# Weight-load layout in DRAM and the sync-queue waits and address computation around weight loads and output stores

A Trainium2 kernel in raw Bass, reviewed for correctness before it was run.

## The reference

~~~python
import numpy as np
import jax
import jax.numpy as jnp
def _softmax(x, axis=-1):
    return jax.nn.softmax(x, axis=axis)
def _gelu(x):
    return jax.nn.gelu(x, approximate=True)
def _silu(x):
    return jax.nn.silu(x)
def _sigmoid(x):
    return jax.nn.sigmoid(x)
def _layernorm(x, axis=-1, eps=1e-05):
    m = jnp.mean(x, axis=axis, keepdims=True)
    v = jnp.var(x, axis=axis, keepdims=True)
    return (x - m) / jnp.sqrt(v + eps)
def _scatter_add(tgt, idx, src, axis=0):
    return tgt.at[idx].add(src)
def _segment_sum(src, seg, n):
    return jax.ops.segment_sum(src, seg, n)
kernel_name = 'mk_adaln_d1_jaxref_r8_e5762d'
def setup_inputs(seed: int=0):
    np.random.seed(seed)
    _w = jnp.asarray
    def _L0_attn_setup():
        import jax, jax.numpy as jnp
        import numpy as np
        D_MODEL = 128
        N_LAYER = 4
        EXPAND = 2
        HEADDIM = 32
        D_STATE = 128
        D_CONV = 4
        NGROUPS = 1
        D_INNER = EXPAND * D_MODEL
        NHEADS = D_INNER // HEADDIM
        CONV_DIM = D_INNER + 2 * NGROUPS * D_STATE
        D_IN_PROJ = 2 * D_INNER + 2 * NGROUPS * D_STATE + NHEADS
        BATCH, SEQLEN = (4, 256)
        def _rmsnorm(x, w, eps=1e-05):
            return x * jax.lax.rsqrt(jnp.mean(x * x, axis=-1, keepdims=True) + eps) * w
        def _mamba2_layer(h, Wi, cw, cb, dtb, Alog, Dh, gw, Wo):
            B, L, _ = h.shape
            zxbcdt = h @ Wi
            z, xBC, dt = jnp.split(zxbcdt, [D_INNER, D_INNER + CONV_DIM], axis=-1)
            xp = jnp.pad(xBC, ((0, 0), (D_CONV - 1, 0), (0, 0)))
            conv = cb + sum((xp[:, k:k + L, :] * cw[:, k] for k in range(D_CONV)))
            xBC = jax.nn.silu(conv)
            xs, Bm, Cm = jnp.split(xBC, [D_INNER, D_INNER + D_STATE], axis=-1)
            xs = xs.reshape(B, L, NHEADS, HEADDIM)
            dt = jax.nn.softplus(dt + dtb)
            A = -jnp.exp(Alog)
            dA = jnp.exp(dt * A)
            dtx = dt[..., None] * xs
            def step(hs, inp):
                dA_t, dtx_t, B_t, C_t = inp
                hs = hs * dA_t[:, :, None, None] + dtx_t[..., None] * B_t[:, None, None, :]
                y = jnp.einsum('bhpn,bn->bhp', hs, C_t)
                return (hs, y)
            h0 = jnp.zeros((B, NHEADS, HEADDIM, D_STATE), h.dtype)
            _, ys = jax.lax.scan(step, h0, (dA.swapaxes(0, 1), dtx.swapaxes(0, 1), Bm.swapaxes(0, 1), Cm.swapaxes(0, 1)))
            y = ys.swapaxes(0, 1) + Dh[None, None, :, None] * xs
            y = y.reshape(B, L, D_INNER)
            y = _rmsnorm(y * jax.nn.silu(z), gw)
            return y @ Wo
        key = jax.random.key(seed)
        ks = jax.random.split(key, 8)
        x = jax.random.normal(ks[0], (BATCH, SEQLEN, D_MODEL), jnp.float32)
        s_in = 1.0 / np.sqrt(D_MODEL)
        s_out = 1.0 / np.sqrt(D_INNER)
        W_in = jax.random.normal(ks[1], (N_LAYER, D_MODEL, D_IN_PROJ), jnp.float32) * s_in
        conv_w = jax.random.normal(ks[2], (N_LAYER, CONV_DIM, D_CONV), jnp.float32) * 0.5
        conv_b = jnp.zeros((N_LAYER, CONV_DIM), jnp.float32)
        dt = jax.random.uniform(ks[3], (N_LAYER, NHEADS), jnp.float32, 0.001, 0.1)
        dt_bias = jnp.log(jnp.expm1(dt))
        A_log = jnp.log(jax.random.uniform(ks[4], (N_LAYER, NHEADS), jnp.float32, 1.0, 16.0))
        D = jnp.ones((N_LAYER, NHEADS), jnp.float32)
        gate_norm_w = jnp.ones((N_LAYER, D_INNER), jnp.float32)
        W_out = jax.random.normal(ks[5], (N_LAYER, D_INNER, D_MODEL), jnp.float32) * s_out
        block_norm_w = jnp.ones((N_LAYER, D_MODEL), jnp.float32)
        final_norm_w = jnp.ones((D_MODEL,), jnp.float32)
        return dict(x=x, W_in=W_in, conv_w=conv_w, conv_b=conv_b, dt_bias=dt_bias, A_log=A_log, D=D, gate_norm_w=gate_norm_w, W_out=W_out, block_norm_w=block_norm_w, final_norm_w=final_norm_w)
    _L0_attn_in = _L0_attn_setup()
    def _L0_ffn_setup():
        import jax, jax.numpy as jnp
        import numpy as np
        D, H, O, E, TOPK = (128, 512, 128, 8, 2)
        B, S = (4, 128)
        key = jax.random.key(seed)
        ks = jax.random.split(key, 12)
        std = 0.02
        return {'hidden_states': jax.random.normal(ks[0], (B, S, D), dtype=jnp.float32), 'norm_weight': jnp.ones((D,), dtype=jnp.float32), 'router_w': jax.random.normal(ks[1], (E, D), dtype=jnp.float32) * std, 'sw1': jax.random.normal(ks[2], (D, H), dtype=jnp.float32) * (1.0 / np.sqrt(D)), 'sb1': jnp.zeros((H,), dtype=jnp.float32), 'sw2': jax.random.normal(ks[3], (H, O), dtype=jnp.float32) * (1.0 / np.sqrt(H)), 'sb2': jnp.zeros((O,), dtype=jnp.float32), 'ew1': jax.random.normal(ks[4], (E, D, H), dtype=jnp.float32) * (1.0 / np.sqrt(D)), 'eb1': jnp.zeros((E, H), dtype=jnp.float32), 'ew2': jax.random.normal(ks[5], (E, H, O), dtype=jnp.float32) * (1.0 / np.sqrt(H)), 'eb2': jnp.zeros((E, O), dtype=jnp.float32)}
    _L0_ffn_in = _L0_ffn_setup()
    _L0_c = _w((lambda *s: np.random.randn(*s).astype(np.float32) * 0.05)(8, 128))
    _L0_wmod = _w((lambda *s: np.random.randn(*s).astype(np.float32) * 0.05)(128, 6 * 128) * 128 ** (-0.5))
    _d = {'L0_attn_x': _L0_attn_in['x'], 'L0_attn_W_in': _L0_attn_in['W_in'], 'L0_attn_conv_w': _L0_attn_in['conv_w'], 'L0_attn_conv_b': _L0_attn_in['conv_b'], 'L0_attn_dt_bias': _L0_attn_in['dt_bias'], 'L0_attn_A_log': _L0_attn_in['A_log'], 'L0_attn_D': _L0_attn_in['D'], 'L0_attn_gate_norm_w': _L0_attn_in['gate_norm_w'], 'L0_attn_W_out': _L0_attn_in['W_out'], 'L0_attn_block_norm_w': _L0_attn_in['block_norm_w'], 'L0_attn_final_norm_w': _L0_attn_in['final_norm_w'], 'L0_ffn_norm_weight': _L0_ffn_in['norm_weight'], 'L0_ffn_router_w': _L0_ffn_in['router_w'], 'L0_ffn_sw1': _L0_ffn_in['sw1'], 'L0_ffn_sb1': _L0_ffn_in['sb1'], 'L0_ffn_sw2': _L0_ffn_in['sw2'], 'L0_ffn_sb2': _L0_ffn_in['sb2'], 'L0_ffn_ew1': _L0_ffn_in['ew1'], 'L0_ffn_eb1': _L0_ffn_in['eb1'], 'L0_ffn_ew2': _L0_ffn_in['ew2'], 'L0_ffn_eb2': _L0_ffn_in['eb2'], 'L0_c': _L0_c, 'L0_wmod': _L0_wmod}
    _x0 = _d['L0_attn_x']
    _d['L0_attn_x'] = jax.random.normal(jax.random.fold_in(jax.random.key(seed), 1), (8, 512, 128), dtype=_x0.dtype)
    del _x0
    return _d
def reference(L0_attn_x, L0_attn_W_in, L0_attn_conv_w, L0_attn_conv_b, L0_attn_dt_bias, L0_attn_A_log, L0_attn_D, L0_attn_gate_norm_w, L0_attn_W_out, L0_attn_block_norm_w, L0_attn_final_norm_w, L0_ffn_norm_weight, L0_ffn_router_w, L0_ffn_sw1, L0_ffn_sb1, L0_ffn_sw2, L0_ffn_sb2, L0_ffn_ew1, L0_ffn_eb1, L0_ffn_ew2, L0_ffn_eb2, L0_c, L0_wmod):
    def _L0_attn_ref(x, W_in, conv_w, conv_b, dt_bias, A_log, D, gate_norm_w, W_out, block_norm_w, final_norm_w):
        import jax, jax.numpy as jnp
        import numpy as np
        D_MODEL = 128
        N_LAYER = 4
        EXPAND = 2
        HEADDIM = 32
        D_STATE = 128
        D_CONV = 4
        NGROUPS = 1
        D_INNER = EXPAND * D_MODEL
        NHEADS = D_INNER // HEADDIM
        CONV_DIM = D_INNER + 2 * NGROUPS * D_STATE
        D_IN_PROJ = 2 * D_INNER + 2 * NGROUPS * D_STATE + NHEADS
        BATCH, SEQLEN = (4, 256)
        def _rmsnorm(x, w, eps=1e-05):
            return x * jax.lax.rsqrt(jnp.mean(x * x, axis=-1, keepdims=True) + eps) * w
        def _mamba2_layer(h, Wi, cw, cb, dtb, Alog, Dh, gw, Wo):
            B, L, _ = h.shape
            zxbcdt = h @ Wi
            z, xBC, dt = jnp.split(zxbcdt, [D_INNER, D_INNER + CONV_DIM], axis=-1)
            xp = jnp.pad(xBC, ((0, 0), (D_CONV - 1, 0), (0, 0)))
            conv = cb + sum((xp[:, k:k + L, :] * cw[:, k] for k in range(D_CONV)))
            xBC = jax.nn.silu(conv)
            xs, Bm, Cm = jnp.split(xBC, [D_INNER, D_INNER + D_STATE], axis=-1)
            xs = xs.reshape(B, L, NHEADS, HEADDIM)
            dt = jax.nn.softplus(dt + dtb)
            A = -jnp.exp(Alog)
            dA = jnp.exp(dt * A)
            dtx = dt[..., None] * xs
            def step(hs, inp):
                dA_t, dtx_t, B_t, C_t = inp
                hs = hs * dA_t[:, :, None, None] + dtx_t[..., None] * B_t[:, None, None, :]
                y = jnp.einsum('bhpn,bn->bhp', hs, C_t)
                return (hs, y)
            h0 = jnp.zeros((B, NHEADS, HEADDIM, D_STATE), h.dtype)
            _, ys = jax.lax.scan(step, h0, (dA.swapaxes(0, 1), dtx.swapaxes(0, 1), Bm.swapaxes(0, 1), Cm.swapaxes(0, 1)))
            y = ys.swapaxes(0, 1) + Dh[None, None, :, None] * xs
            y = y.reshape(B, L, D_INNER)
            y = _rmsnorm(y * jax.nn.silu(z), gw)
            return y @ Wo
        h = x
        for l in range(N_LAYER):
            h = h + _mamba2_layer(_rmsnorm(h, block_norm_w[l]), W_in[l], conv_w[l], conv_b[l], dt_bias[l], A_log[l], D[l], gate_norm_w[l], W_out[l])
        return _rmsnorm(h, final_norm_w)
    def _L0_ffn_ref(hidden_states, norm_weight, router_w, sw1, sb1, sw2, sb2, ew1, eb1, ew2, eb2):
        import jax, jax.numpy as jnp
        import numpy as np
        D, H, O, E, TOPK = (128, 512, 128, 8, 2)
        B, S = (4, 128)
        b, s, d = hidden_states.shape
        var = jnp.mean(jnp.square(hidden_states), axis=-1, keepdims=True)
        normed = hidden_states * jax.lax.rsqrt(var + 1e-08) * norm_weight
        shared = jnp.maximum(normed @ sw1 + sb1, 0.0) @ sw2 + sb2
        flat = normed.reshape(-1, d)
        T = flat.shape[0]
        probs = jax.nn.sigmoid(flat @ router_w.T)
        scores, idx = jax.lax.top_k(probs, TOPK)
        w = scores / (jnp.sum(scores, axis=-1, keepdims=True) + 1e-06)
        comb = jnp.zeros((T, E), dtype=flat.dtype)
        comb = comb.at[jnp.arange(T)[:, None], idx].add(w)
        h = jnp.maximum(jnp.einsum('td,edh->teh', flat, ew1) + eb1[None, :, :], 0.0)
        eo = jnp.einsum('teh,eho->teo', h, ew2) + eb2[None, :, :]
        routed = jnp.einsum('teo,te->to', eo, comb)
        return shared + routed.reshape(b, s, -1)
    x = L0_attn_x
    mod = (_silu(L0_c) @ L0_wmod).reshape(L0_c.shape[0], 6, 1, -1)
    sa, ca, ga, sb, cb, gb = (mod[:, 0], mod[:, 1], mod[:, 2], mod[:, 3], mod[:, 4], mod[:, 5])
    ga = (2 * (ga >= 0) - 1) * jnp.maximum(jnp.abs(ga), 0.25)
    gb = (2 * (gb >= 0) - 1) * jnp.maximum(jnp.abs(gb), 0.25)
    h = _layernorm(x, axis=-1) * (1 + ca) + sa
    x = x + ga * _L0_attn_ref(h, L0_attn_W_in, L0_attn_conv_w, L0_attn_conv_b, L0_attn_dt_bias, L0_attn_A_log, L0_attn_D, L0_attn_gate_norm_w, L0_attn_W_out, L0_attn_block_norm_w, L0_attn_final_norm_w)
    h = _layernorm(x, axis=-1) * (1 + cb) + sb
    x = x + gb * _L0_ffn_ref(h, L0_ffn_norm_weight, L0_ffn_router_w, L0_ffn_sw1, L0_ffn_sb1, L0_ffn_sw2, L0_ffn_sb2, L0_ffn_ew1, L0_ffn_eb1, L0_ffn_ew2, L0_ffn_eb2)
    return x
_drawn_inputs = setup_inputs
def setup_inputs(seed=0):
    import zlib
    import numpy as np
    out = dict(_drawn_inputs(seed))
    spreads = {'L0_attn_conv_b': (0.0, 0.1),
     'L0_attn_D': (1.0, 0.2),
     'L0_attn_gate_norm_w': (1.0, 0.2),
     'L0_attn_block_norm_w': (1.0, 0.2),
     'L0_attn_final_norm_w': (1.0, 0.2),
     'L0_ffn_norm_weight': (1.0, 0.2),
     'L0_ffn_sb1': (0.0, 0.462),
     'L0_ffn_sb2': (0.0, 0.302),
     'L0_ffn_eb1': (0.0, 0.686),
     'L0_ffn_eb2': (0.0, 0.48)}
    factors = {}
    for name, (base, spread) in spreads.items():
        noise = np.random.default_rng([zlib.crc32(name.encode()), seed]).standard_normal(out[name].shape)
        drawn = base * np.exp(spread * noise) if base else spread * noise
        out[name] = jnp.asarray(drawn.astype(out[name].dtype))
    for name, factor in factors.items():
        out[name] = (out[name] * factor).astype(out[name].dtype)
    return out
~~~

## The kernel before

This version passed the check below.

Parts that the change does not touch are left out, as marked.

~~~python
import concourse.bass as bass
from concourse import mybir
from contextlib import ExitStack
F32 = mybir.dt.float32
BF16 = mybir.dt.bfloat16
F32R = mybir.dt.float32r
ACT = mybir.ActivationFunctionType
ALU = mybir.AluOpType
AX = mybir.AxisListType
P = 128
NB, L, DM = 8, 512, 128
NL, DI, NH, HD, DS = 4, 256, 8, 32, 128
CH = 128
NC = L // CH
NE, HE = 8, 512
STEPS = NL * NB
EXPLN = "natural_log_exp_and_others"
C_WDT, C_BNW, C_CW, C_CB, C_DTB, C_NA, C_D, C_GW = 0, 32, 33, 49, 53, 54, 55, 57
NPAR = 60
NX = NE + 1
HT = HE // P
F_B1, F_B2, F_NW, F_FW, F_RW = 0, NX * HT, NX * HT + NX, NX * HT + NX + 1, NX * HT + NX + 2
NPAR2 = F_RW + NE
K_ID, K_ONE, K_MASK, K_SEL, K_SELX = 0, 128, 256, 768, 1792
K_SELD, K_M1, K_M2, K_EPS5, K_EPS8, K_TRI = 2048, 2080, 2081, 2082, 2083, 2084
NCST = K_TRI + 64
W_COL = [DI, DI + P, 2 * DI, 2 * DI + DS, 0, P]
SILU_TURN = [2, 3, 0, 1, 4, 5]
X0, X1, TB, TC = 0, 1, 2, 3
def wait(eng, sem, value):
    if isinstance(value, int) and value <= 0:
        return
    eng.wait_ge(sem, value)
def build(nc, x, w_in, w_out, par, cst, c_t, wmod, par2, w1, w2, out):
    ctx = ExitStack()
    with ctx:
        scope = [ctx]
        def sb(name, cols, dt=F32, parts=P):
            return scope[0].enter_context(nc.sbuf_tensor(name, [parts, cols], dt))
        def sem(name):
            return ctx.enter_context(nc.semaphore(name))
        bank = [ctx.enter_context(nc.psum_tensor(f"bank{i}", [P, 512], F32)) for i in range(8)]
        h = sb("h", NB * L)
        xT = sb("xT", NB * L)
        PAR = sb("PAR", NL * NPAR)
        CST = sb("CST", NCST)
        MOD = sb("MOD", 48)
# ... lines 48 to 57 left out
        RAW = [sb(f"RAW{w}", NX * HE) for w in range(2)]
        scope[0] = ExitStack()
        WA = [sb(f"WA{t}", P) for t in range(6)]
        WDT = sb("WDT", 32)
        WO_raw, WO = sb("WO_raw", 2 * DM), sb("WO", 2 * DM)
        sqh, lnm, rB, hn = sb("sqh", L), sb("lnm", L), sb("rB", L), sb("hn", L)
        cv = [sb(f"cv{t}", L) for t in range(4)]
# ... lines 65 to 75 left out
        E = [sb(f"E{g}", 512) for g in range(2)]
        M = [sb(f"M{g}", 512) for g in range(2)]
        S = [None] + [sb(f"S{c}", DI) for c in range(1, NC)]
# ... lines 79 to 87 left out
        xn = sb("xn", 2 * L)
        cT, cS, wm = sb("cT", NB), sb("cS", NB), sb("wm", 6 * DM)
        gsg = sb("gsg", 16)
        scope[0].close()
        scope[0] = ctx
        WH = [sb(f"WH{w}", NX * HE, F32R) for w in range(2)]
        WL = [sb(f"WL{w}", NX * HE, F32R) for w in range(2)]
        nH, nL = sb("nH", 2 * L, F32R), sb("nL", 2 * L, F32R)
        hr = [RAW[0][:, t * L:(t + 1) * L] for t in range(HT)]
        hH = [sb(f"hH{t}", L, F32R) for t in range(HT)]
        hL = [sb(f"hL{t}", L, F32R) for t in range(HT)]
        sqf, lnf, rf, nT = sb("sqf", L), sb("lnf", L), sb("rf", L), sb("nT", L)
        pr, prx, rnk, pm, cmb, cr = [sb(n, 32) for n in ("pr", "prx", "rnk", "pm", "cmb", "cr")]
        cgt, ceq = sb("cgt", 256), sb("ceq", 256)
        csum = sb("csum", 4)
        C3 = sb("C3", P, BF16)
        CT = sb("CT", L, BF16, parts=32)
        eb, ec, acc, fo, ob = [RAW[1][:, t * L:(t + 1) * L] for t in range(5)]
        gaf = sb("gaf", NB)
        s_cst, s_x, s_par, s_mod = sem("cst_in"), sem("x_in"), sem("par_in"), sem("mod_in")
        const_v, const_p = sem("const_v"), sem("const_p")
        bn_v, rstd_a, xn_v, xt_mm, xt_ev = sem("bn_v"), sem("rstd_a"), sem("xn_v"), sem("xt_mm"), sem("xt_ev")
        cs_a, mod_mm, mod_v = sem("cs_a"), sem("mod_mm"), sem("mod_v")
        wa = [sem(f"wa{t}") for t in range(6)]
        s_wo, p4_in = sem("wo_in"), sem("p4_in")
        wdt_a, hup, sqh_a, ms_mm, rb_a, hn_v = sem("wdt_a"), sem("hup"), sem("sqh_a"), sem("ms_mm"), sem("rb_a"), sem("hn_v")
        dt_mm, pj_mm, tap_v, silu_a, dtc_v, dta_a, tr_mm = sem("dt_mm"), sem("pj_mm"), sem("tap_v"), sem("silu_a"), sem("dtc_v"), sem("dta_a"), sem("tr_mm")
        g_mm, t_mm, t_ev, d_mm, e_a, m_v, y_mm = sem("g_mm"), sem("t_mm"), sem("t_ev"), sem("d_mm"), sem("e_a"), sem("m_v"), sem("y_mm")
        px_p, st_mm, s_v, e2_mm, e2_a, yi_mm = sem("px_p"), sem("st_mm"), sem("s_v"), sem("e2_mm"), sem("e2_a"), sem("yi_mm")
        dx_v, fin_v, fin_p, wos_a = sem("dx_v"), sem("fin_v"), sem("fin_p"), sem("wos_a")
        sq_a, ss_mm, ry_a, out_mm, o_v = sem("sq_a"), sem("ss_mm"), sem("ry_a"), sem("out_mm"), sem("o_v")
        s_ffw, s_out = sem("ffw_in"), sem("out_done")
        wh_a, wl_v, c3_v = sem("wh_a"), sem("wl_v"), sem("c3_v")
        pa, pv, pm_mm = sem("prep_a"), sem("prep_v"), sem("prep_mm")
        u_mm, r_a, r_v, hi_a, lo_v, dn_mm = sem("u_mm"), sem("r_a"), sem("r_v"), sem("hi_a"), sem("lo_v"), sem("dn_mm")
        cb_mm, eo_a, ec_v, acc_p, fo_v, ft_mm, ob_a = [sem(n) for n in ("cb_mm", "eo_a", "ec_v", "acc_p", "fo_v", "ft_mm", "ob_a")]
        def steps(eng, body):
            body(0, A=True, B=False, C=False, N=True)
            body(1, A=True, B=True, C=False, N=True)
            body(2, A=True, B=True, C=True, N=True)
            with eng.Fori(3, STEPS - 1) as k:
                body(k, A=True, B=True, C=True, N=True)
            body(STEPS - 1, A=True, B=True, C=True, N=False)
            body(STEPS, A=False, B=True, C=True, N=False)
            body(STEPS + 1, A=False, B=False, C=True, N=False)
        def blocks(eng, body):
            body(0, prep=True)
            with eng.Fori(1, NB - 1) as b:
                body(b, prep=True)
            body(NB - 1, prep=False)
        block = ctx.enter_context(nc.Block())
        @block.sync
        def _(sp):
            sp.dma_start(CST[:, :], cst).then_inc(s_cst, 16)
            for q in range(4):
                sp.dma_start(xin[:, q * 1024:(q + 1) * 1024].rearrange("p (n d) -> p n d", d=DM),
                             x[q * 1024:(q + 1) * 1024, :].rearrange("(n p) d -> p n d", p=P)).then_inc(s_x, 16)
            sp.dma_start(cT[:, :], c_t).then_inc(s_mod, 16)
            sp.dma_start(wm[:, :], wmod).then_inc(s_mod, 16)
            sp.dma_start(PAR[:, :], par).then_inc(s_par, 16)
            for t in range(6):
                sp.dma_start(WA[t][:, :], w_in[0, :, W_COL[t]:W_COL[t] + P]).then_inc(wa[t], 16)
            sp.dma_start(PAR2[:, :], par2).then_inc(s_ffw, 16)
            for w, src in enumerate((w1, w2)):
                sp.dma_start(RAW[w][:, :], src).then_inc(s_ffw, 16)
            def body(k, A, B, C, N):
                if B:
                    j = k - 1
                    lj = sp.snap(j // NB)
                    wait(sp, wos_a, 2 * j)
                    sp.wait_ge(s_par, 16)
                    sp.dma_start(WO_raw[:, :].rearrange("p (t n) -> p t n", t=2),
                                 w_out[lj, :, :].rearrange("(t p) n -> p t n", p=P)).then_inc(s_wo, 16)
                if N:
                    ln = sp.snap((k + 1) // NB)
                for t in range(6):
                    if N:
                        wait(sp, pj_mm, 6 * k + t + 1)
                        sp.wait_ge(s_par, 16)
                        sp.dma_start(WA[t][:, :], w_in[ln, :, W_COL[t]:W_COL[t] + P]).then_inc(wa[t], 16)
                if A:
                    wait(sp, dtc_v, 11 * k + 9)
                    wait(sp, e2_mm, 2 * k)
                    for c in range(NC):
                        sp.dma_start(P4[:, c * CH:(c + 1) * CH], p2[32 * c:32 * c + 32, :]).then_inc(p4_in, 16)
            steps(sp, body)
            def store(b):
                sp.wait_ge(ob_a, b + 1)
                sp.wait_ge(s_ffw, 48)
                sp.dma_start(out[bass.ds(b * L, L), :].rearrange("(s p) d -> p s d", p=P),
                             ob.rearrange("p (s d) -> p s d", s=4)).then_inc(s_out, 16)
            store(0)
            with sp.Fori(1, NB) as b:
                store(b)
            sp.wait_ge(s_out, 16 * NB)
        @block.tensor
        def _(pe):
            mm = nc.tensor.matmul
            pe.wait_ge(cs_a, 1)
            pe.wait_ge(s_mod, 32)
            for i in range(6):
                ins = mm(bank[4][:, 8 * i:8 * i + 8], wm[:, i * DM:(i + 1) * DM], cS[:, :], start=True, stop=True)
            ins.then_inc(mod_mm, 1)
            pe.wait_ge(s_cst, 16)
            def turn_input(b):
                for half, free in enumerate((hup, xt_ev)):
                    wait(pe, xn_v, 3 * b + 2 + half)
                    wait(pe, free, b)
                    for n in range(4):
                        ins = nc.tensor.transpose(bank[half][:, n * P:(n + 1) * P],
                                                  xn[:, half * L + n * P:half * L + (n + 1) * P], ident)
                    ins.then_inc(xt_mm, 1)
            turn_input(0)
            with pe.Fori(1, NB) as b:
                turn_input(b)
            def body(k, A, B, C, N):
                j, i2 = k - 1, k - 2
                if A:
                    wait(pe, hn_v, k + 1)
                    wait(pe, wdt_a, k + 1)
                    wait(pe, dta_a, 6 * k)
                    for c in range(NC):
                        ins = mm(bank[4][32 * c:32 * c + 32, 0:CH], WDT[:, :], hn[:, c * CH:(c + 1) * CH],
                                 start=True, stop=True, tile_position=(0, 32 * c))
                    ins.then_inc(dt_mm, 1)
                def project(t):
                    wait(pe, wa[t], 16 * (k + 1))
                    if t < 2:
                        wait(pe, silu_a, 6 * k - 1 + t)
                    else:
                        wait(pe, tap_v, 16 * k + 4 * (t - 1))
                    mm(bank[t % 2][:, :], WA[t][:, :], hn[:, :], start=True, stop=True).then_inc(pj_mm, 1)
                if A:
                    project(0)
                    project(1)
                if C:
                    wait(pe, sq_a, 2 * (i2 + 1))
                    wait(pe, fin_v, 4 * (i2 + 1))
                    mm(bank[3][:, :], mean256[:, :], sqy[0][:, :], start=True, stop=False)
                    mm(bank[3][:, :], mean256[:, :], sqy[1][:, :], start=False, stop=True).then_inc(ss_mm, 1)
                    wait(pe, wos_a, 2 * (i2 + 1))
                    mm(bank[2][:, :], WO[:, 0:DM], y2[0][:, :], start=True, stop=False)
                    mm(bank[2][:, :], WO[:, DM:2 * DM], y2[1][:, :], start=False, stop=True).then_inc(out_mm, 1)
                def turn(c):
                    if c == 0:
# ... lines 233 to 312 left out
                if B:
                    wait(pe, m_v, 8 * j + 8)
                    mm(bank[5][:, 128:512], selxb[0:32, 0:P], P4[:, 128:512], start=True, stop=True).then_inc(e2_mm, 1)
                    wait(pe, s_v, 5 * j + 5)
                    for t in range(2):
# ... lines 318 to 328 left out
                if B:
                    wait(pe, e2_a, 2 * j + 1)
                    mm(bank[5][:, 128:512], selxb[0:32, P:2 * P], P4[:, 128:512], start=True, stop=True).then_inc(e2_mm, 1)
                if A:
                    wait(pe, dta_a, 6 * k + 5)
# ... lines 334 to 372 left out
            NEXT = {4: square_mean, 11: mean, 16: variance, 24: square_mean_2, 29: logits}
            OWN = {2: turn_weights}
# ... lines 375 to 379 left out
                    ep = (e - 1) % NX
                    for t in range(HT):
                        if e == 0 and t == 0:
                            wait(pe, pv, 25 * b + 7)
                            wait(pe, pa, 11 * b + 10)
                        if first and t == 0:
                            wait(pe, wl_v, 2 * e + 1)
                        if t < HT - 1:
                            wait(pe, r_a, 3 * q - 2 + t)
                        else:
                            wait(pe, r_v, q)
                        w = slice(e * HE + t * P, e * HE + (t + 1) * P)
                        nh = nH[:, bass.ds((b % 2) * L, L)]
                        nl = nL[:, bass.ds((b % 2) * L, L)]
                        mm(bank[t][:, :], WH[0][:, w], nh, start=True, stop=False)
                        mm(bank[t][:, :], WH[0][:, w], nl, start=False, stop=False)
                        mm(bank[t][:, :], WL[0][:, w], nh, start=False, stop=True).then_inc(u_mm, 1)
                        if down:
                            down_product(q - 1, ep, t, first)
                        if prep and HT * e + t in NEXT:
                            NEXT[HT * e + t](b + 1)
                        if HT * e + t in OWN:
                            OWN[HT * e + t](b)
                    if down and ep > 0:
                        wait(pe, ec_v, b * NE - 1 if e == 0 else b * NE + ep - 1)
                        if ep == 1:
                            wait(pe, pv, 25 * b + 25)
                            wait(pe, ob_a, b)
                        mm(bank[6][:, :], selb[0:32, (ep - 1) * P:ep * P], CT[:, :],
                           start=True, stop=True).then_inc(cb_mm, 1)
                    if e == 1 and not first:
                        turn_out(b - 1)
            def down_product(q, e, t, first):
                if t == 0:
                    wait(pe, eo_a, q if e == 0 else q - 1)
                    if first:
                        wait(pe, wl_v, 2 * e + 2)
                wait(pe, lo_v, HT * q + t + 1)
                wait(pe, hi_a, HT * q + t + 1)
                w = slice(e * HE + t * P, e * HE + (t + 1) * P)
                dst = bank[4 + e % 2]
                mm(dst[:, :], WH[1][:, w], hH[t][:, :], start=(t == 0), stop=False)
                mm(dst[:, :], WH[1][:, w], hL[t][:, :], start=False, stop=False)
                mm(dst[:, :], WL[1][:, w], hH[t][:, :], start=False, stop=(t == HT - 1)).then_inc(dn_mm, 1)
            def turn_out(b):
                wait(pe, fo_v, b + 1)
                wait(pe, ec_v, NE * (b + 1))
                for c in range(4):
                    ins = nc.tensor.transpose(bank[6][:, c * P:(c + 1) * P], fo[:, c * P:(c + 1) * P], ident)
                ins.then_inc(ft_mm, 1)
            for piece in NEXT.values():
                piece(0)
            blocks(pe, body_ff)
            for t in range(HT):
                down_product(NB * NX - 1, NX - 1, t, False)
            wait(pe, ec_v, NB * NE - 1)
            mm(bank[6][:, :], selb[0:32, (NE - 1) * P:NE * P], CT[:, :],
               start=True, stop=True).then_inc(cb_mm, 1)
            turn_out(NB - 1)
        @block.scalar
        def _(act):
            f = nc.scalar.activation
            act.wait_ge(s_mod, 32)
            f(cS[:, :], cT[:, :], ACT.Silu).then_inc(cs_a, 1)
            nc.scalar.preload_act_table_set(EXPLN)
            act.wait_ge(s_par, 16)
            act.wait_ge(s_cst, 16)
            na = PAR[:, :].rearrange("p (l n) -> p l n", n=NPAR)[:, :, C_NA]
            f(na, na, ACT.Exp).then_inc(rstd_a, 1)
            act.wait_ge(bn_v, 64)
            f(lnv[:, :], mv[:, :].rearrange("p (n two) -> p n two", two=2)[:, :, 1], ACT.Ln, bias=eps5).then_inc(rstd_a, 1)
            act.wait_ge(rstd_a, 2)
            f(rstd[:, :], lnv[:, :], ACT.Exp, scale=-0.5).then_inc(rstd_a, 1)
            act.wait_ge(mod_v, 6)
            with act.Fori(0, NB) as b:
                hb = act.snap(b * L)
                act.wait_ge(xt_mm, 2 * b + 1)
                f(h[:, bass.ds(hb, L)], bank[0][:, :], ACT.Identity, scale=MOD[:, bass.ds(b + 8, 1)],
                  bias=MOD[:, bass.ds(b, 1)]).then_inc(hup, 1)
                act.wait_ge(xt_mm, 2 * b + 2)
                f(xT[:, bass.ds(hb, L)], bank[1][:, :], ACT.Copy).then_inc(xt_ev, 1)
            def norm_square(n):
                wait(act, dt_mm, n)
                f(WDT[:, :], PAR[:, bass.ds(n // NB * NPAR + C_WDT, 32)], ACT.Copy).then_inc(wdt_a, 1)
                wait(act, hup, n + 1)
                wait(act, ms_mm, n)
                f(sqh[:, :], h[:, bass.ds(n % NB * L, L)], ACT.Square).then_inc(sqh_a, 1)
            def norm_root(n):
                wait(act, ms_mm, n + 1)
                wait(act, hn_v, n)
                f(lnm[:, :], bank[5][:, :], ACT.Ln, bias=eps5).then_inc(rb_a, 1)
                wait(act, rb_a, 2 * n + 1)
                f(rB[:, :], lnm[:, :], ACT.Exp, scale=-0.5).then_inc(rb_a, 1)
            def body(k, A, B, C, N):
                j, i2 = k - 1, k - 2
                if C:
                    for t in range(2):
                        wait(act, fin_p, 4 * i2 + 2 + 2 * t)
                        wait(act, ss_mm, i2)
                        f(sqy[t][:, :], y2[t][:, :], ACT.Square).then_inc(sq_a, 1)
                nc.scalar.preload_act_table_set(EXPLN)
# ... lines 481 to 509 left out
                if B:
                    for i in range(4, 6):
                        decay_exp(i)
                    wait(act, s_wo, 16 * (j + 1))
                    wait(act, out_mm, j)
                    gw = act.snap(j // NB * NPAR + C_GW)
                    for t in range(2):
                        f(WO[:, t * DM:(t + 1) * DM], WO_raw[:, t * DM:(t + 1) * DM], ACT.Copy,
                          scale=PAR[:, bass.ds(gw + t, 1)]).then_inc(wos_a, 1)
                    for i in range(6, 8):
# ... lines 520 to 522 left out
                if B:
                    wait(act, e2_mm, 2 * j + 1)
                    wait(act, fin_v, 4 * j)
                    f(E2[0][:, :], bank[5][:, 128:512], ACT.Exp).then_inc(e2_a, 1)
# ... lines 527 to 530 left out
                if B:
                    wait(act, e2_mm, 2 * j + 2)
                    f(E2[1][:, :], bank[5][:, 128:512], ACT.Exp).then_inc(e2_a, 1)
                if A:
# ... lines 535 to 555 left out
            steps(act, body)
            act.wait_ge(s_ffw, 48)
            act.wait_ge(hup, NB + STEPS)
            act.wait_ge(fin_v, 4 * STEPS)
# ... lines 560 to 590 left out
            NEXT = {2: square_h, 6: root_h, 14: square_x, 18: root_x, 22: square_m, 26: root_m, 28: halve, 31: exp_logits}
# ... lines 592 to 638 left out
        def _(dve):
            tt, ts, stt = nc.vector.tensor_tensor, nc.vector.tensor_scalar, nc.vector.scalar_tensor_tensor
            cp = nc.vector.tensor_copy
            nc.vector.memset(mean128[:, :], 1.0 / DM).then_inc(const_v, 1)
            nc.vector.memset(mean256[:, :], 1.0 / DI).then_inc(const_v, 1)
            nc.vector.memset(ones_row[:, :], 1.0).then_inc(const_v, 1)
# ... lines 645 to 651 left out
            dve.wait_ge(s_x, 64)
            with dve.Fori(0, 32) as n:
                nc.vector.bn_stats(bst[:, bass.ds(n * 6, 6)], xin[:, bass.ds(n * P, P)]).then_inc(bn_v, 1)
            dve.wait_ge(bn_v, 32)
# ... lines 656 to 675 left out
            def normalise(b):
                xb = xin[:, bass.ds(b * L, L)]
                xnv = xn[:, 0:L].rearrange("p (n d) -> p n d", d=DM)
                mean = mv[:, bass.ds(b * 8, 8)].rearrange("p (n two) -> p n two", two=2)[:, :, 0:1].to_broadcast([P, 4, DM])
                rs = rstd[:, bass.ds(b * 4, 4)].unsqueeze(2).to_broadcast([P, 4, DM])
                wait(dve, xt_mm, 2 * b)
                tt(xnv, xb.rearrange("p (n d) -> p n d", d=DM), mean, ALU.subtract).then_inc(xn_v, 1)
                wait(dve, xn_v, 3 * b + 1)
                tt(xnv, xnv, rs, ALU.mult).then_inc(xn_v, 1)
                cp(xn[:, L:2 * L], xb).then_inc(xn_v, 1)
            normalise(0)
            with dve.Fori(1, NB) as b:
                normalise(b)
            def body(k, A, B, C, N):
                j, i2 = k - 1, k - 2
                if A:
                    pk = dve.snap(k // NB * NPAR)
                    wait(dve, dt_mm, k + 1)
                    ts(u[:, :], bank[4][:, 0:CH], PAR[:, bass.ds(pk + C_DTB, 1)], None, ALU.add).then_inc(dtc_v, 1)
                def convolve(t):
                    cw = pk + C_CW + 4 * t
                    wait(dve, pj_mm, 6 * k + t + 1)
                    wait(dve, silu_a, 6 * (k - 1) + SILU_TURN[t] + 1)
                    src = bank[t % 2]
                    ts(cv[t][:, :], src[:, :], PAR[:, bass.ds(cw + 3, 1)], PAR[:, bass.ds(pk + C_CB + t, 1)],
                       ALU.mult, ALU.add).then_inc(tap_v, 1)
                    for s in range(1, 4):
                        wait(dve, tap_v, 16 * k + 4 * t + s)
                        stt(out=cv[t][:, s:L], in0=src[:, 0:L - s], scalar=PAR[:, bass.ds(cw + 3 - s, 1)],
                            in1=cv[t][:, s:L], op0=ALU.mult, op1=ALU.add).then_inc(tap_v, 1)
                def apply_decay(i):
# ... lines 707 to 724 left out
                if B:
                    pj = dve.snap(j // NB * NPAR)
                    for t in range(2):
                        wait(dve, silu_a, 6 * j + 3 + t)
# ... lines 729 to 756 left out
                    cp(p1[:, :], r1[:, :]).then_inc(dtc_v, 1)
                    convolve(3)
                    wait(dve, dtc_v, 11 * k + 7)
                    stt(out=r2[:, :], in0=p1[:, :], scalar=CST[:, K_M2:K_M2 + 1], in1=r1[:, :],
                        op0=ALU.mult, op1=ALU.add).then_inc(dtc_v, 1)
                if B:
                    apply_decay(4)
                if A:
                    wait(dve, dtc_v, 11 * k + 8)
                    wait(dve, p4_in, 64 * k)
                    cp(p2[:, :], r2[:, :]).then_inc(dtc_v, 1)
                if B:
                    apply_decay(5)
                if A:
                    wait(dve, dta_a, 6 * k + 4)
                    tt(wdec[:, :], dt_[:, :], ecs[:, :], ALU.mult).then_inc(dtc_v, 1)
                    wait(dve, dtc_v, 11 * k + 9)
                    ts(spend[:, :], CST[:, K_SELD:K_SELD + 32], p2[:, CH - 1:CH], None, ALU.mult).then_inc(dtc_v, 1)
                if B:
                    apply_decay(6)
                    apply_decay(7)
                    wait(dve, st_mm, 2 * j + 1)
                    wait(dve, yi_mm, 2 * j)
                    cp(S[1][:, :], bank[4][:, 0:DI]).then_inc(s_v, 1)
                    for c in range(2, NC):
                        wait(dve, s_v, 5 * j + 2 * c - 3)
                        tt(stmp[:, :].rearrange("p (h d) -> p h d", h=NH), S[c - 1][:, :].rearrange("p (h d) -> p h d", h=NH),
                           dec[:, (c - 1) * NH:c * NH].unsqueeze(2).to_broadcast([P, NH, HD]), ALU.mult).then_inc(s_v, 1)
                        wait(dve, s_v, 5 * j + 2 * c - 2)
                        if c == 3:
                            wait(dve, st_mm, 2 * j + 2)
                        new = bank[4][:, DI:2 * DI] if c == 2 else bank[4][:, 0:DI]
                        tt(S[c][:, :], stmp[:, :], new, ALU.add).then_inc(s_v, 1)
                    for t in range(2):
                        if t == 0:
                            wait(dve, y_mm, 4 * j + 4)
                        wait(dve, dx_v, 2 * j + 1 + t)
                        tt(yt[t][:, :], yt[t][:, :], bank[6 + t][:, :], ALU.add).then_inc(fin_v, 1)
                        wait(dve, yi_mm, 2 * j + 1 + t)
                        wait(dve, e2_a, 2 * j + 1 + t)
                        tt(ti[t][:, :], bank[2 + t][:, 128:512], E2[t][:, :], ALU.mult).then_inc(fin_v, 1)
                if N:
                    norm_apply(k + 1)
            def norm_apply(n):
                wait(dve, rb_a, 2 * n + 2)
                wait(dve, pj_mm, 6 * n)
                stt(out=hn[:, :], in0=h[:, bass.ds(n % NB * L, L)], scalar=PAR[:, bass.ds(n // NB * NPAR + C_BNW, 1)],
                    in1=rB[:, :], op0=ALU.mult, op1=ALU.mult).then_inc(hn_v, 1)
            norm_apply(0)
            steps(dve, body)
            dve.wait_ge(hup, NB + STEPS)
            tt(gaf[:, :], MOD[:, 16:24], PAR2[:, F_FW:F_FW + 1].to_broadcast([P, NB]), ALU.mult).then_inc(c3_v, 1)
            nc.vector.memset(C3[:, :], 0.0).then_inc(c3_v, 1)
            dve.wait_ge(c3_v, 2)
            def v(ins, n=0, own=None):
                ins.then_inc(pv, 1)
                if own:
                    wait(dve, pv, 25 * n + own)
            def four(t):
                return t[:, :].rearrange("p (s e) -> p s e", s=4)
            def pairs(t):
                return t[:, :].rearrange("p (s e f) -> p s e f", s=4, e=NE)
            def add_mamba(n):
                xb = xT[:, bass.ds(n * L, L)]
                wait(dve, pa, 11 * n + 3)
                wait(dve, pv, 25 * n - 18)
                v(stt(out=nT[:, :], in0=h[:, bass.ds(n * L, L)], scalar=gaf[:, bass.ds(n, 1)], in1=rf[:, :],
                      op0=ALU.mult, op1=ALU.mult), n, 1)
                v(tt(xb, nT[:, :], xb, ALU.add), n, 2)
            def centre(n):
                wait(dve, pm_mm, 6 * n + 2)
                v(tt(nT[:, :], xT[:, bass.ds(n * L, L)], bank[7][:, :], ALU.subtract))
            def modulate(n):
                wait(dve, pa, 11 * n + 6)
                v(tt(nT[:, :], nT[:, :], rf[:, :], ALU.mult), n, 4)
                v(ts(nT[:, :], nT[:, :], MOD[:, bass.ds(n + 32, 1)], MOD[:, bass.ds(n + 24, 1)], ALU.mult, ALU.add))
            def scale(n):
                wait(dve, pa, 11 * n + 9)
                v(stt(out=nT[:, :], in0=nT[:, :], scalar=PAR2[:, F_NW:F_NW + 1], in1=rf[:, :], op0=ALU.mult, op1=ALU.mult))
            def halve(n):
                par = bass.ds((n % 2) * L, L)
                wait(dve, pa, 11 * n + 10)
                v(tt(nL[:, par], nT[:, :], nH[:, par].bitcast(F32), ALU.subtract))
            def sigmoid(n):
                wait(dve, pa, 11 * n + 11)
                v(ts(prx[:, :], pr[:, :], 1.0, None, ALU.add), n, 8)
                v(nc.vector.reciprocal(pm[:, :], prx[:, :]), n, 9)
            def rank(n):
                inner, outer = four(pm).unsqueeze(2).to_broadcast([P, 4, NE, NE]), four(pm).unsqueeze(3).to_broadcast([P, 4, NE, NE])
                tri = CST[:, K_TRI:K_TRI + 64].rearrange("p (e f) -> p e f", e=NE).unsqueeze(1).to_broadcast([P, 4, NE, NE])
                v(tt(pairs(cgt), inner, outer, ALU.is_gt))
                v(tt(pairs(ceq), inner, outer, ALU.is_equal), n, 11)
                v(tt(pairs(ceq), pairs(ceq), tri, ALU.mult), n, 12)
                v(tt(cgt[:, :], cgt[:, :], ceq[:, :], ALU.add), n, 13)
                v(nc.vector.tensor_reduce(rnk[:, :], cgt[:, :].rearrange("p (q f) -> p q f", f=NE), AX.X, ALU.add), n, 14)
            def routing(n):
                v(stt(out=pm[:, :], in0=rnk[:, :], scalar=1.5, in1=pm[:, :], op0=ALU.is_lt, op1=ALU.mult), n, 15)
                v(nc.vector.tensor_reduce(csum[:, :], four(pm), AX.X, ALU.add), n, 16)
                v(ts(csum[:, :], csum[:, :], 1e-6, None, ALU.add), n, 17)
                v(nc.vector.reciprocal(csum[:, :], csum[:, :]), n, 18)
                v(tt(four(cmb), four(pm), csum[:, :].unsqueeze(2).to_broadcast([P, 4, NE]), ALU.mult), n, 19)
# ... lines 858 to 869 left out
            NEXT = {8: add_mamba, 12: centre, 20: modulate, 27: scale, 29: halve, 32: sigmoid, 33: rank, 34: routing, 35: parts}
            OWN = {4: weights_in}
# ... lines 872 to 921 left out
        def _(pool):
# ... lines 923 to 956 left out
            for e in range(1, NX):
                add_expert(e, 0)
            with pool.Fori(1, NB) as b:
                for e in range(1, NX):
                    add_expert(NE * b + e, b)
def constants():
    import numpy as np
    c = np.zeros((P, NCST), np.float32)
    p, t = np.arange(P)[:, None], np.arange(P)[None, :]
    c[:, K_ID:K_ID + P] = p == t
    c[:, K_ONE:K_ONE + P] = 1.0
    c[:, K_MASK:K_MASK + 512] = np.tile(np.where(t >= p, 0.0, -1e30), (1, 4))
    row, head = p % 32, p % 8
    used = row < 24
    c[:, K_SEL:K_SEL + 1024] = used & (head == np.arange(1024)[None, :] // P)
    c[:, K_SELX:K_SELX + 256] = used & (head == np.arange(256)[None, :] // HD)
    q = np.arange(32)[None, :]
    c[:, K_SELD:K_SELD + 32] = used & (head == q % 8) & (p // 32 == q // 8)
    c[:, K_M1] = -(row[:, 0] >= 8).astype(np.float32)
    c[:, K_M2] = -(row[:, 0] >= 16).astype(np.float32)
    c[:, K_EPS5], c[:, K_EPS8] = 1e-5, 1e-8
    e = np.arange(64)[None, :]
    c[:, K_TRI:K_TRI + 64] = (e % 8) < (e // 8)
    return c
def parameters(v):
    import numpy as np
    out = np.zeros((P, NL, NPAR), np.float32)
    w_dt = v["L0_attn_W_in"][:, :, 768:776]
    for part in range(3):
        out[:, :, C_WDT + 8 * part:C_WDT + 8 * part + 8] = w_dt.transpose(1, 0, 2)
        for c in range(NC):
            q = 32 * c + 8 * part
            out[q:q + 8, :, C_DTB] = v["L0_attn_dt_bias"].T
            out[q:q + 8, :, C_NA] = v["L0_attn_A_log"].T
    out[:, :, C_BNW] = v["L0_attn_block_norm_w"].T
    cw = v["L0_attn_conv_w"].reshape(NL, 4, P, 4)
    out[:, :, C_CW:C_CW + 16] = cw.transpose(2, 0, 1, 3).reshape(P, NL, 16)
    out[:, :, C_CB:C_CB + 4] = v["L0_attn_conv_b"].reshape(NL, 4, P).transpose(2, 0, 1)
    out[:, :, C_D:C_D + 2] = np.repeat(v["L0_attn_D"], HD, axis=1).reshape(NL, 2, P).transpose(2, 0, 1)
    out[:, :, C_GW:C_GW + 2] = v["L0_attn_gate_norm_w"].reshape(NL, 2, P).transpose(2, 0, 1)
    return out.reshape(P, NL * NPAR)
def feed_forward(v):
    import numpy as np
    out = np.zeros((P, NPAR2), np.float32)
    b1 = np.concatenate([v["L0_ffn_sb1"][None], v["L0_ffn_eb1"]])
    out[:, F_B1:F_B1 + NX * HT] = b1.reshape(NX * HT, P).T
    out[:, F_B2:F_B2 + NX] = np.concatenate([v["L0_ffn_sb2"][None], v["L0_ffn_eb2"]]).T
    out[:, F_NW] = v["L0_ffn_norm_weight"]
    out[:, F_FW] = v["L0_attn_final_norm_w"]
    out[:, F_RW:F_RW + NE] = v["L0_ffn_router_w"].T
    w1 = np.concatenate([v["L0_ffn_sw1"][None], v["L0_ffn_ew1"]]).transpose(1, 0, 2).reshape(P, NX * HE)
    w2 = np.concatenate([v["L0_ffn_sw2"][None], v["L0_ffn_ew2"]]).reshape(NX, HT, P, DM)
    w2 = w2.transpose(2, 0, 1, 3).reshape(P, NX * HE)
    return out, np.ascontiguousarray(w1), np.ascontiguousarray(w2)
def kernel(**inputs):
    import numpy as np
    import concourse.bacc as bacc
    from concourse.bass_utils import run_bass_kernel_spmd
    v = {n: np.asarray(a) for n, a in inputs.items()}
    par2, w1, w2 = feed_forward(v)
    arrays = {
        "x_in": v["L0_attn_x"].reshape(NB * L, DM),
        "w_in": v["L0_attn_W_in"],
        "w_out": v["L0_attn_W_out"],
        "par_in": parameters(v),
        "cst_in": constants(),
        "c_in": np.ascontiguousarray(v["L0_c"].T),
        "wmod_in": v["L0_wmod"],
        "par2_in": par2,
        "w1_in": w1,
        "w2_in": w2,
    }
    arrays = {n: np.ascontiguousarray(a) for n, a in arrays.items()}
    nc = bacc.Bacc("TRN2", target_bir_lowering=False, num_devices=1)
    args = [nc.dram_tensor(n, a.shape, mybir.dt.from_np(a.dtype), kind="ExternalInput").ap() for n, a in arrays.items()]
    out = nc.dram_tensor("out", (NB * L, DM), F32, kind="ExternalOutput").ap()
    build(nc, *args, out)
    r = run_bass_kernel_spmd(nc, [arrays], core_ids=[0])
    return r.results[0]["out"].reshape(NB, L, DM)
~~~

## The change

The host now packs the input projection as contiguous 128x128 tiles and the output projection partition-major, so that each weight load is one flat slice viewed as `(p n) -> p n`. The sync engine computes its DRAM offsets with `snap` before it waits, so the address arithmetic is done by the time the buffer is free. Constant waits are taken out of the repeated bodies: the parameter wait leaves the weight loads, the `s_ffw` wait stands once before the stores, and the `e2_mm` wait is issued only when stage B exists. The tensor and vector engines now wait for the feed-forward inputs themselves before their second phase.

~~~diff
--- before.py
+++ after.py
@@ -137,45 +137,46 @@
             body(NB - 1, prep=False)
         block = ctx.enter_context(nc.Block())
         @block.sync
         def _(sp):
+            def rows(src, at, n):
+                return src[bass.ds(at, P * n)].rearrange("(p n) -> p n", n=n)
             sp.dma_start(CST[:, :], cst).then_inc(s_cst, 16)
             for q in range(4):
                 sp.dma_start(xin[:, q * 1024:(q + 1) * 1024].rearrange("p (n d) -> p n d", d=DM),
                              x[q * 1024:(q + 1) * 1024, :].rearrange("(n p) d -> p n d", p=P)).then_inc(s_x, 16)
             sp.dma_start(cT[:, :], c_t).then_inc(s_mod, 16)
             sp.dma_start(wm[:, :], wmod).then_inc(s_mod, 16)
             sp.dma_start(PAR[:, :], par).then_inc(s_par, 16)
             for t in range(6):
-                sp.dma_start(WA[t][:, :], w_in[0, :, W_COL[t]:W_COL[t] + P]).then_inc(wa[t], 16)
+                sp.dma_start(WA[t][:, :], rows(w_in, t * P * P, P)).then_inc(wa[t], 16)
             sp.dma_start(PAR2[:, :], par2).then_inc(s_ffw, 16)
             for w, src in enumerate((w1, w2)):
                 sp.dma_start(RAW[w][:, :], src).then_inc(s_ffw, 16)
             def body(k, A, B, C, N):
                 if B:
                     j = k - 1
-                    lj = sp.snap(j // NB)
+                    at_j = sp.snap(j // NB * (2 * DM * P))
                     wait(sp, wos_a, 2 * j)
-                    sp.wait_ge(s_par, 16)
-                    sp.dma_start(WO_raw[:, :].rearrange("p (t n) -> p t n", t=2),
-                                 w_out[lj, :, :].rearrange("(t p) n -> p t n", p=P)).then_inc(s_wo, 16)
+                    sp.dma_start(WO_raw[:, :], rows(w_out, at_j, 2 * DM)).then_inc(s_wo, 16)
                 if N:
-                    ln = sp.snap((k + 1) // NB)
+                    at = [sp.snap((k + 1) // NB * (6 * P * P) + t * P * P) for t in range(6)]
                 for t in range(6):
                     if N:
                         wait(sp, pj_mm, 6 * k + t + 1)
-                        sp.wait_ge(s_par, 16)
-                        sp.dma_start(WA[t][:, :], w_in[ln, :, W_COL[t]:W_COL[t] + P]).then_inc(wa[t], 16)
-                if A:
+                        sp.dma_start(WA[t][:, :], rows(w_in, at[t], P)).then_inc(wa[t], 16)
+                if A:
+                    if B:
+                        wait(sp, e2_mm, 2 * k)
                     wait(sp, dtc_v, 11 * k + 9)
-                    wait(sp, e2_mm, 2 * k)
                     for c in range(NC):
                         sp.dma_start(P4[:, c * CH:(c + 1) * CH], p2[32 * c:32 * c + 32, :]).then_inc(p4_in, 16)
             steps(sp, body)
+            sp.wait_ge(s_ffw, 48)
             def store(b):
+                first_row = sp.snap(b * L)
                 sp.wait_ge(ob_a, b + 1)
-                sp.wait_ge(s_ffw, 48)
-                sp.dma_start(out[bass.ds(b * L, L), :].rearrange("(s p) d -> p s d", p=P),
+                sp.dma_start(out[bass.ds(first_row, L), :].rearrange("(s p) d -> p s d", p=P),
                              ob.rearrange("p (s d) -> p s d", s=4)).then_inc(s_out, 16)
             store(0)
             with sp.Fori(1, NB) as b:
                 store(b)
@@ -426,8 +427,9 @@
                 wait(pe, ec_v, NE * (b + 1))
                 for c in range(4):
                     ins = nc.tensor.transpose(bank[6][:, c * P:(c + 1) * P], fo[:, c * P:(c + 1) * P], ident)
                 ins.then_inc(ft_mm, 1)
+            pe.wait_ge(s_ffw, 48)
             for piece in NEXT.values():
                 piece(0)
             blocks(pe, body_ff)
             for t in range(HT):
@@ -803,8 +805,9 @@
                 stt(out=hn[:, :], in0=h[:, bass.ds(n % NB * L, L)], scalar=PAR[:, bass.ds(n // NB * NPAR + C_BNW, 1)],
                     in1=rB[:, :], op0=ALU.mult, op1=ALU.mult).then_inc(hn_v, 1)
             norm_apply(0)
             steps(dve, body)
+            dve.wait_ge(s_ffw, 48)
             dve.wait_ge(hup, NB + STEPS)
             tt(gaf[:, :], MOD[:, 16:24], PAR2[:, F_FW:F_FW + 1].to_broadcast([P, NB]), ALU.mult).then_inc(c3_v, 1)
             nc.vector.memset(C3[:, :], 0.0).then_inc(c3_v, 1)
             dve.wait_ge(c3_v, 2)
@@ -1007,18 +1010,21 @@
     w1 = np.concatenate([v["L0_ffn_sw1"][None], v["L0_ffn_ew1"]]).transpose(1, 0, 2).reshape(P, NX * HE)
     w2 = np.concatenate([v["L0_ffn_sw2"][None], v["L0_ffn_ew2"]]).reshape(NX, HT, P, DM)
     w2 = w2.transpose(2, 0, 1, 3).reshape(P, NX * HE)
     return out, np.ascontiguousarray(w1), np.ascontiguousarray(w2)
+def projection(v):
+    import numpy as np
+    return np.stack([v["L0_attn_W_in"][:, :, c:c + P] for c in W_COL], axis=1).reshape(-1)
 def kernel(**inputs):
     import numpy as np
     import concourse.bacc as bacc
     from concourse.bass_utils import run_bass_kernel_spmd
     v = {n: np.asarray(a) for n, a in inputs.items()}
     par2, w1, w2 = feed_forward(v)
     arrays = {
         "x_in": v["L0_attn_x"].reshape(NB * L, DM),
-        "w_in": v["L0_attn_W_in"],
-        "w_out": v["L0_attn_W_out"],
+        "w_in": projection(v),
+        "w_out": v["L0_attn_W_out"].reshape(NL, 2, P, DM).transpose(0, 2, 1, 3).reshape(-1),
         "par_in": parameters(v),
         "cst_in": constants(),
         "c_in": np.ascontiguousarray(v["L0_c"].T),
         "wmod_in": v["L0_wmod"],
~~~

## The check

The check is the build for the chip, then a run in the instruction-level simulator with its race detector on. The run must end, and the outputs must be finite and agree with the reference within bounds. The ways it can end:

A. it passes
B. a data race: two accesses to the same memory (SBUF, PSUM or DRAM) that nothing orders, a PSUM bank conflict among them
C. a semaphore race: a wait that different increments can meet, or an increment or clear that is not ordered with a wait and can change what the wait sees
D. deadlock or hang: instructions wait on each other for ever, whether the build finds the cycle, the simulator stops, or the run times out
E. NaN or inf turns up in an output or on the way
F. wrong values: finite, but they differ from the reference by more than the check allows
G. a read of memory that was never written or still holds another tile's data, or an access out of bounds
H. the build refuses the kernel: no space, an operand or instruction that the hardware rules do not allow, or a check of the builder such as low-precision accumulation
I. the chip stops the program with an error

## The review, before the run

**Layout of `w_in`.** `projection` stacks `W_in[:, :, c:c+P]` on axis 1, which gives [4, 6, 128, 128]. Tile (l, t) therefore starts at l·98304 + t·16384, and row d holds 128 contiguous values. The kernel uses `(k + 1) // NB * (6 * P * P) + t * P * P`, the same offset. The largest k with N set is 30, so the layer is 31 // 8 = 3. The last slice ends at 294912 + 81920 + 16384 = 393216, exactly the size of the array. The first loads use `t * P * P` for layer 0.

**Layout of `w_out`.** `reshape(NL, 2, P, DM).transpose(0, 2, 1, 3)` puts value (l, t, p, n) at l·32768 + p·256 + t·128 + n. `rows(w_out, at_j, 2 * DM)` fills `WO_raw[p, t*128 + n]`, the same content as the old `"(t p) n -> p t n"`. The largest j is 31, so the slice ends at 131072, which is in bounds.

**Removed `s_par` waits.** The weight DMAs neither read nor write PAR. `WA[t]` is overwritten after `wait(sp, pj_mm, 6 * k + t + 1)`. PE reached that matmul only after `wa[t] >= 16*(k+1)`, so the previous write and read are both ordered. `WO_raw` is protected by `wos_a` at 2j, and ACT waits for `s_wo` at 16(j+1).

The other question is whether a PAR reader relied on the SP wait. ACT has its own `act.wait_ge(s_par, 16)`. In the visible code, DVE's first PAR read on the step path is `norm_apply(0)`, behind `rb_a` at 2, which ACT increments after that wait. The chain does not pass through SP.

**Semaphore counts.** `wa[t]` still gets 16 per step and `s_wo` 16 per j. A new `wa[t]` DMA starts only after PE consumed the previous count, so no two in-flight DMAs share that semaphore.

**`e2_mm` wait.** A without B occurs only at k = 0, where the old wait had the integer value 0 and `wait` dropped it. At k >= 1 the wait for 2k remains. It and the `dtc_v` wait both still precede the four P4 DMAs, and SP does nothing between them. Swapping the two cannot create a cycle.

**`s_ffw`.** PAR2 and the two RAW loads give 3·16 = 48, and all are issued before the first step. The single SP wait comes before `store(0)`, so every store is still ordered after the RAW[1] load underneath `ob`. The added PE and DVE waits use the same total and depend on no later event, so they cannot block for ever. They only add order before the reads of PAR2.

**`store`.** `snap(b * L)` gives the same row start. `ob_a` at b+1 still precedes the DMA, and the final wait for `16 * NB` is unchanged.

**Aliasing of the two scopes.** The attention buffers are reused by the feed-forward tiles. The change issues no new late DMA into them: the last WA, WO and P4 loads keep the same consumers and completion waits.

**Builder rules.** `snap` already received plain integers in the old bodies (`lj` with j = 0), so the unrolled trips are fine. SP now keeps six tile offsets and `at_j` live in the loop, a modest register load. WA rows are 512 bytes and WO rows 1024 bytes, both with a contiguous last dimension. The SBUF side is the whole tile with partitions in dim 0.

**Least trusted place.** This is `src[bass.ds(at, P * n)]`: a one-dimensional DRAM tensor, indexed by a lone dynamic slice and then rearranged. The old code used dynamic slices only on tensors with more dimensions. A builder restriction there would be a refusal. Nothing shown suggests one, and dynamic slices followed by `rearrange` already worked for `out`.

**Numerics.** The arithmetic is untouched; only the placement of data in DRAM changed.

Chances: A 0.89, B 0.02, C 0.01, D 0.01, E 0.005, F 0.015, G 0.01, H 0.035, I 0.005.

Forecast: A

## The result

The version passed the check.

## An earlier try

An earlier version of this change read memory that it had not written, or went out of bounds:

~~~text
RuntimeError: Attempt to read data for sbuf tensor PAR2 (id: 20) accessed memory that's uninitialized
~~~

From that version to this one:

~~~diff
--- before.py
+++ after.py
@@ -143,42 +143,45 @@
             sp.dma_start(CST[:, :], cst).then_inc(s_cst, 16)
             for q in range(4):
                 sp.dma_start(xin[:, q * 1024:(q + 1) * 1024].rearrange("p (n d) -> p n d", d=DM),
                              x[q * 1024:(q + 1) * 1024, :].rearrange("(n p) d -> p n d", p=P)).then_inc(s_x, 16)
             sp.dma_start(cT[:, :], c_t).then_inc(s_mod, 16)
             sp.dma_start(wm[:, :], wmod).then_inc(s_mod, 16)
             sp.dma_start(PAR[:, :], par).then_inc(s_par, 16)
             for t in range(6):
                 sp.dma_start(WA[t][:, :], rows(w_in, t * P * P, P)).then_inc(wa[t], 16)
+            sp.dma_start(PAR2[:, :], par2).then_inc(s_ffw, 16)
+            for w, src in enumerate((w1, w2)):
+                sp.dma_start(RAW[w][:, :], src).then_inc(s_ffw, 16)
             def body(k, A, B, C, N):
                 if B:
                     j = k - 1
                     at_j = sp.snap(j // NB * (2 * DM * P))
                     wait(sp, wos_a, 2 * j)
                     sp.dma_start(WO_raw[:, :], rows(w_out, at_j, 2 * DM)).then_inc(s_wo, 16)
                 if N:
                     at = [sp.snap((k + 1) // NB * (6 * P * P) + t * P * P) for t in range(6)]
                 for t in range(6):
                     if N:
                         wait(sp, pj_mm, 6 * k + t + 1)
                         sp.dma_start(WA[t][:, :], rows(w_in, at[t], P)).then_inc(wa[t], 16)
                 if A:
-                    decays_ready, p4_read = sp.snap(11 * k + 9), sp.snap(2 * k)
-                    wait(sp, dtc_v, decays_ready)
                     if B:
-                        wait(sp, e2_mm, p4_read)
+                        wait(sp, e2_mm, 2 * k)
+                    wait(sp, dtc_v, 11 * k + 9)
                     for c in range(NC):
                         sp.dma_start(P4[:, c * CH:(c + 1) * CH], p2[32 * c:32 * c + 32, :]).then_inc(p4_in, 16)
             steps(sp, body)
+            sp.wait_ge(s_ffw, 48)
             def store(b):
+                first_row = sp.snap(b * L)
                 sp.wait_ge(ob_a, b + 1)
-                sp.wait_ge(s_ffw, 48)
-                sp.dma_start(out[bass.ds(b * L, L), :].rearrange("(s p) d -> p s d", p=P),
+                sp.dma_start(out[bass.ds(first_row, L), :].rearrange("(s p) d -> p s d", p=P),
                              ob.rearrange("p (s d) -> p s d", s=4)).then_inc(s_out, 16)
             store(0)
             with sp.Fori(1, NB) as b:
                 store(b)
             sp.wait_ge(s_out, 16 * NB)
         @block.tensor
         def _(pe):
             mm = nc.tensor.matmul
             pe.wait_ge(cs_a, 1)
@@ -419,18 +422,19 @@
                 mm(dst[:, :], WH[1][:, w], hH[t][:, :], start=(t == 0), stop=False)
                 mm(dst[:, :], WH[1][:, w], hL[t][:, :], start=False, stop=False)
                 mm(dst[:, :], WL[1][:, w], hH[t][:, :], start=False, stop=(t == HT - 1)).then_inc(dn_mm, 1)
             def turn_out(b):
                 wait(pe, fo_v, b + 1)
                 wait(pe, ec_v, NE * (b + 1))
                 for c in range(4):
                     ins = nc.tensor.transpose(bank[6][:, c * P:(c + 1) * P], fo[:, c * P:(c + 1) * P], ident)
                 ins.then_inc(ft_mm, 1)
+            pe.wait_ge(s_ffw, 48)
             for piece in NEXT.values():
                 piece(0)
             blocks(pe, body_ff)
             for t in range(HT):
                 down_product(NB * NX - 1, NX - 1, t, False)
             wait(pe, ec_v, NB * NE - 1)
             mm(bank[6][:, :], selb[0:32, (NE - 1) * P:NE * P], CT[:, :],
                start=True, stop=True).then_inc(cb_mm, 1)
             turn_out(NB - 1)
@@ -796,18 +800,19 @@
                 if N:
                     norm_apply(k + 1)
             def norm_apply(n):
                 wait(dve, rb_a, 2 * n + 2)
                 wait(dve, pj_mm, 6 * n)
                 stt(out=hn[:, :], in0=h[:, bass.ds(n % NB * L, L)], scalar=PAR[:, bass.ds(n // NB * NPAR + C_BNW, 1)],
                     in1=rB[:, :], op0=ALU.mult, op1=ALU.mult).then_inc(hn_v, 1)
             norm_apply(0)
             steps(dve, body)
+            dve.wait_ge(s_ffw, 48)
             dve.wait_ge(hup, NB + STEPS)
             tt(gaf[:, :], MOD[:, 16:24], PAR2[:, F_FW:F_FW + 1].to_broadcast([P, NB]), ALU.mult).then_inc(c3_v, 1)
             nc.vector.memset(C3[:, :], 0.0).then_inc(c3_v, 1)
             dve.wait_ge(c3_v, 2)
             def v(ins, n=0, own=None):
                 ins.then_inc(pv, 1)
                 if own:
                     wait(dve, pv, 25 * n + own)
             def four(t):
~~~

## Which parts matter

Each of these was run through the same check:

- the change without its part at lines 149 to 162 (from `sp.dma_start(WA[t][:, :], w_in[0, :, W_COL[t]:W_COL[t] + P]).then_inc(`) of the kernel before: was refused by the build ("IndexError: too many indices for AP: access pattern is 1-dimensional, but 3 were indexed /   line 1041, in kernel: build(nc, *args, out) /   line 139, in build: @block.sync")
- the change without its part at lines 174 to 430 (from `def store(b):`) of the kernel before: passed the check

## Why

**Flat weights.** The packing and the address must agree. `projection` puts tile (l, t) at l·98304 + t·16384, and `(k + 1) // NB * (6 * P * P) + t * P * P` gives the same number. With N set, k is at most 30, so the last slice ends at 294912 + 81920 + 16384 = 393216, the array's size. For `w_out`, `.transpose(0, 2, 1, 3)` gives row p the values of rows p and 128 + p side by side, as the old `"(t p) n -> p t n"` did.

A half-made change fails in two ways. With the part at lines 149 to 162 left out, `w_in[0, :, ...]` indexes the flat array, and the build refuses with "access pattern is 1-dimensional, but 3 were indexed". Dropping only the `w_out` transpose would keep the size and hand row p rows 2p and 2p + 1: finite wrong values by the arithmetic, not run.

**Refilling the weight buffers.** `wait(sp, pj_mm, 6 * k + t + 1)` holds the next load of `WA[t]` until its matmul is done, and that matmul waited for `wa[t]` at 16(k + 1). `wait(sp, wos_a, 2 * j)` does the same for `WO_raw`. These loads touch no PAR bytes, so the removed `s_par` waits guarded nothing in them. The first readers of PAR in the lines shown are still ordered by ACT's own `act.wait_ge(s_par, 16)`.

**P4.** A without B occurs only at k = 0, where 2k is 0 and `wait` already issued nothing. At k ≥ 1 both waits still precede the four copies. The ninth `dtc_v` increment of a step is the copy into `p2`, which follows `wait(dve, p4_in, 64 * k)`, so the previous four copies have landed. Swapping the two waits leaves the same condition. This part was not left out in any run shown.

**PAR2 and RAW.** Three loads give 3·16 = 48 on `s_ffw`, issued before the first step. The earlier try did not have these three lines in the sync block; the diff to this version adds them and removes no other load of them. It ended with a read of uninitialised PAR2. DVE's `tt(gaf[:, :], ...)` reads PAR2, and in that try the wait shown directly before it was on `hup`, not on `s_ffw`. That fits the message, but the message does not name the instruction.

This version restores the loads and also adds waits on PE and DVE. The run with the part at lines 174 to 430 left out passed; that part takes in the PE wait and the rewritten `store`, so neither is needed to pass. Neither of the runs with a part left out removed the DVE wait. The kernel before passed with the loads and without that wait in the lines shown, which suggests that the loads alone would have repaired the earlier try; no run shown settles it.

**Stores.** No clear of `s_ffw` is shown, so one wait at 48 before the loop holds for every trip. `ob_a` at b + 1 still orders each store after its data. `first_row` is the old value b·L, computed earlier.

## On a chip

Nothing shown gives a time, so whether contiguous weight slices or earlier address arithmetic save anything on a chip is open. Per the Trainium skill's page "DMA: Bandwidth & Descriptors", intermediate counts do not say which bytes have landed; in the lines shown, the three loads that share `s_ffw` are awaited only at their full sum of 48. No chip run is shown.

## The review in hindsight

The forecast was right. Two steps decided it: the offset arithmetic for `w_in` and `w_out`, worked to the last slice, and the count "PAR2 and the two RAW loads give 3·16 = 48, and all are issued before the first step". The second is the point where the earlier try fell, since those three lines were missing there.

The place it trusted least, `src[bass.ds(at, P * n)]` on a one-dimensional tensor, was accepted by the build. The refusal seen with a part left out concerns the old three-index form on the flat array.

One gap remains. The review says of the new PE and DVE waits that they "only add order before the reads of PAR2", and does not ask what had ordered those reads. In the lines shown, the wait directly before DVE's `gaf` read was on `hup`, no DVE wait before it was on `s_ffw`, and ACT's `act.wait_ge(s_ffw, 48)` comes after its steps. Following that read back to its load would have shown that, in those lines, nothing but the new wait ties it to `s_ffw` directly. The outcome does not change.

## What to carry to other kernels

When loads are rearranged, list every buffer they fill and confirm that each load is still issued and that each reading engine has a path back to its semaphore: the earlier try lost the PAR2 load and ended in an uninitialised read. When a DRAM array is repacked on the host, change every index expression on it together, and work its offsets out to the last slice. Here a leftover three-index access was refused at build, but an offset or transpose slip of the right size has no such guard.
